# A change to a kernel

A Trainium2 kernel in raw Bass. Each change is traced through the code before it is run; then its result is given, and at the end why.

## The inputs

From the reference program:

~~~python
kernel_name = 'mk_flamingo_gated_d4_seqx_r8_f17b95'
~~~

The reference program's inputs, by name, type and shape:

~~~text
x: float32 [16, 64, 128]
ctx_1024: float32 [16, 64, 128]
mask_BxS_ff1: float32 [16, 64]
mask_BxS2_ik0: int32 [16, 64]
g_xattn: float32 [4]
g_ffn: float32 [4]
L0_ffn_gate_w: float32 [8, 128]
L0_ffn_gate_b: float32 [8]
L0_ffn_w1: float32 [8, 128, 512]
L0_ffn_b1: float32 [8, 512]
L0_ffn_w2: float32 [8, 512, 128]
L0_ffn_b2: float32 [8, 128]
L1_xattn_wq: float32 [128, 128]
L1_xattn_bq: float32 [128]
L1_xattn_wk: float32 [128, 128]
L1_xattn_bk: float32 [128]
L1_xattn_wv: float32 [128, 128]
L1_xattn_bv: float32 [128]
L1_xattn_wo: float32 [128, 128]
L1_xattn_bo: float32 [128]
L1_ffn_Wg: float32 [8, 128]
L1_ffn_W1: float32 [8, 352, 128]
L1_ffn_W2: float32 [8, 128, 352]
L1_ffn_W3: float32 [8, 352, 128]
L2_xattn_Ws: float32 [128, 128]
L2_xattn_W: float32 [128, 128]
L2_xattn_w: float32 [128, 1]
L2_xattn_b: float32 [1, 128]
L2_xattn_Wcw: float32 [1, 128]
L2_xattn_bcw: float32 [1]
L2_xattn_Wcb: float32 [1, 128]
L2_xattn_bcb: float32 [1]
L2_ffn_Wg: float32 [16, 128]
L2_ffn_W1: float32 [16, 128, 128]
L2_ffn_b1: float32 [16, 128]
L2_ffn_W2: float32 [16, 128, 128]
L2_ffn_b2: float32 [16, 128]
L2_ffn_W3: float32 [16, 128, 128]
L2_ffn_b3: float32 [16, 128]
L3_xattn_W_q: float32 [128, 128]
L3_xattn_W_k: float32 [128, 128]
L3_xattn_W_v: float32 [128, 128]
L3_xattn_W_o: float32 [128, 128]
L3_ffn_shared_up: float32 [1, 128, 512]
L3_ffn_shared_down: float32 [1, 512, 128]
L3_ffn_routed_up: float32 [8, 128, 512]
L3_ffn_routed_down: float32 [8, 512, 128]
L3_ffn_router_w: float32 [128, 8]
~~~

## The kernel

This version passes the check below. Parts that the changes do not touch are left out, as marked.

~~~python
import itertools
from contextlib import ExitStack
import numpy as np
import concourse.bass as bass
from concourse import mybir
F32 = mybir.dt.float32
F32R = mybir.dt.float32r
BF16 = mybir.dt.bfloat16
I32 = mybir.dt.int32
ACT = mybir.ActivationFunctionType
ALU = mybir.AluOpType
AX = mybir.AxisListType.X
P = 128
B, S = 16, 64
T = B * S
TILES = T // P
HALF = T // 2
HT = TILES // 2
HEADS, HD = 16, 8
PAIRS = B // 2
EPS = 1e-5
# ... lines 22 to 43 stand in the diff
    "p_attn1": {"rope": (4, S), "hmask": (4,), "rmask": (2,), "abias": (7,), "attn1": (6, P), "wg0": (8,), "gb0": (8,), "mb0": (8, 5)},
    "p_rest": {"attn3": (6, P), "wg1": (8,), "wg2": (16,), "before": (4, 4), "wg3": (8,), "l2w": (2, P), "l2pad": (63,), "l2uv": (2,), "l2b": (3,),
               "perm": (P,), "mb2": (16, 2), "mb2out": (P,)},
    "p_bf16": {"ident16": (P,), "warm": (4 * P,)},
# ... lines 48 to 51 left out
def flamingo(nc, a, out):
    ctx = ExitStack()
    with ctx:
# ... lines 55 to 60 left out
        n_hi = sb("n_hi", [P, T], F32R)
        n_lo = sb("n_lo", [P, T], F32R)
# ... lines 63 to 72 left out
        work = sb("work", [P, 12 * T])
# ... lines 74 to 77 left out
        h_act = sb("h_act", [P, 2, T])
        h_hi = sb("h_hi", [P, 2, T], F32R)
        h_lo = sb("h_lo", [P, 2, T], F32R)
# ... lines 81 to 83 left out
        for name, fields in PACKS.items():
            total = sum(int(np.prod(shape)) for shape in fields.values())
            tile = sb(name, [P, total], BF16 if name == "p_bf16" else F32)
            at_col = 0
            for field, shape in fields.items():
                size = int(np.prod(shape))
# ... lines 90 to 93 left out
        ident, cen_w, tg = packed["ident"], packed["cen"], packed["gates"]
# ... lines 95 to 110 left out
        gT = sb("gT", [16, T])
# ... lines 112 to 116 left out
        ps = ctx.enter_context(nc.psum_tensor("ps", [P, 8, 512], F32))
# ... lines 118 to 122 left out
        SCB = (2, 0)
        DOTS = (6, 5)
# ... lines 125 to 128 left out
        VBANK = (6, 0)
        pairs = work[:, 0:12 * T].rearrange("p (r c) -> p r c", r=6)
        g_all = work[:, 4 * T:12 * T].rearrange("p (e t) -> p e t", e=8)
# ... lines 132 to 138 stand in the diff
            return w[:, (e % 8) * 2 * P:(e % 8 + 1) * 2 * P]
        def down2(e):
            at_col = STAGE * 2 * P + (e % 8) * P
            return w_f32[:, at_col:at_col + P]
# ... lines 143 to 148 left out
        ln = {k: sem(f"ln_{k}") for k in ("mean", "xc", "sq", "var", "eps", "rstd", "bc", "n", "hi", "lo")}
        pre = {k: sem(f"pre_{k}") for k in ("kv", "scan", "proj", "k", "v", "vcp", "txt", "txtcp", "uv", "uvcp", "uv_dram", "uv_in", "wo")}
        at = {k: sem(f"at_{k}") for k in ("q", "qT", "q_rows_lo", "q_rows_hi", "kexp", "sc", "max", "sub", "exp", "tr", "trcp", "pv", "ao", "aot", "aocp", "proj")}
        x2 = {k: sem(f"x2_{k}") for k in ("feat", "fb", "sumA", "sumB", "tanh", "dot", "soft", "exp", "wb", "tw", "d", "bc")}
        once = {k: sem(f"rt_{k}") for k in ("logit", "cur", "e", "w", "gtr", "gT", "rows")}
        mo = [{k: sem(f"m{m.layer}_{k}") for k in ["hid", "act", "h_used", "whu", "wlu", "wlu_first"] + ["mul"] * m.gated
              + (["scaled", "sel"] if m.layer == 2 else ["hi", "lo", "whd", "wld", "wld_first", "gate", "acc"]) + ["xn"] * (m.layer == 3)} for m in MOES]
        w_in = [[sem(f"w{m.layer}_in{u}") for u in range(m.slots if m.layer != 2 else 0)] for m in MOES]
        w2_up_in, w2_down_in = [sem(f"w2_up_in{u}") for u in range(STAGE)], [sem(f"w2_down_in{u}") for u in range(8)]
        g_in = [sem(f"g_in{e}") for e in range(8)]
# ... lines 159 to 165 left out
                ins.then_inc(s, 1)
                eng.wait_ge(s, count[0])
            return link
# ... lines 169 to 178 stand in the diff
            if e < first:
                eng.wait_ge(s[f"wl{part}_first"], e + 1)
            else:
# ... lines 182 to 187 stand in the diff
            return (pairs[:, g % 6].rearrange("p (f s) -> p f s", s=S), bcast(features[:, f:f + 32], 2, S), bcast(txt[:, b * S:(b + 1) * S], 1, 32))
        block = ctx.enter_context(nc.Block())
        @block.sync
        def _(sp):
            sp.dma_start(x[:, :], a["xT"]).then_inc(in_x, 16)
            sp.dma_start(packed["p_first"][:, :], a["p_first"]).then_inc(in_pack["p_first"], 16)
            sp.dma_start(ctxT[:, :], a["ctxT"]).then_inc(in_ctx, 16)
            sp.dma_start(packed["p_attn1"][:, :], a["p_attn1"]).then_inc(in_pack["p_attn1"], 16)
            sp.dma_start(packed["p_rest"][:, :], a["p_rest"]).then_inc(in_pack["p_rest"], 16)
            def load(m, e):
# ... lines 198 to 201 left out
                dst = w_f32[:, u * m.width:(u + 1) * m.width]
                src = a[f"w{m.layer}"][bass.ds(e, 1)].rearrange("e p w -> (e p) w")
                sp.dma_start(dst, src).then_inc(w_in[m.layer][u], 16)
            def load_up2(e):
                m = MOES[2]
                if e >= STAGE:
                    low_ready(sp, m, e - STAGE, "u")
                src = a["w2"][bass.ds(e, 1), :, 0:m.up].rearrange("e p w -> (e p) w")
                sp.dma_start(up2_f32(e), src).then_inc(w2_up_in[e % STAGE], 16)
# ... lines 211 to 222 stand in the diff
                    last = MOES[m.layer - 1]
                    low_ready(sp, last, last.experts - 1, "u")
                    if m.layer != 3:
                        low_ready(sp, last, last.experts - 1, "d")
                if m.layer == 2:
                    for e in range(STAGE):
                        load_up2(e)
                    for e in range(8):
                        load_down2(e)
                    for e in range(STAGE, 12):
                        load_up2(e)
# ... lines 234 to 247 stand in the diff
                        sp.wait_ge(mo[2]["h_used"], last.total)
                    load(m, e)
                if m.layer == 0:
                    sp.dma_start(packed["p_bf16"][:, :].bitcast(mybir.dt.uint16), a["p_bf16"]).then_inc(in_pack["p_bf16"], 16)
                    sp.dma_start(qmask[:, :], a["mask_rows"]).then_inc(in_pack["mask"], 16)
                for e in range(m.slots, 2 * m.slots):
                    load(m, e)
                if m.layer == 0:
                    sp.wait_ge(pre["uvcp"], 1)
                    sp.dma_start(uv_rows, uv_line[:, :]).then_inc(pre["uv_dram"], 16)
                    sp.wait_ge(pre["uv_dram"], 16)
                    for r in range(2):
                        line = bcast(uv_rows[r].rearrange("(b s) -> b s", s=S), 1, 2)
                        for q in range(4):
                            sp.dma_start(uv[32 * q:32 * q + 32, r], line).then_inc(pre["uv_in"], 16)
                sp.wait_ge(once["gT"], m.layer + 1)
                sp.dma_start(g_rows[m.layer], gT[0:m.routed, :]).then_inc(once["rows"], 16)
                sp.wait_ge(once["rows"], 16 * (m.layer + 1))
# ... lines 266 to 269 left out
            for t in range(2):
                sp.wait_ge(x_done[t], 8)
                sp.dma_start(out[:, half(t)], x[:, half(t)]).then_inc(s_out, 16)
            sp.wait_ge(s_out, 32)
        @block.tensor
        def _(pe):
# ... lines 276 to 282 left out
            def norm_var(j, t):
                pe.wait_ge(ln["sq"], 2 * j + t + 1)
                for i in range(HT):
                    c = t * HT + i
                    mm = pe.matmul(ps[:, 2 + t, i:i + 1], sq[:, c * P:(c + 1) * P], var_w[:, :], start=True, stop=True)
                mm.then_inc(ln["var"], 1)
            def norm_spread(j, t):
                pe.wait_ge(ln["rstd"], 2 * j + t + 1)
                for i in range(HT):
                    c = t * HT + i
                    mm = pe.matmul(ps[:, 4 + t, i * P:(i + 1) * P], rstd[:, c:c + 1].broadcast_to([P, P]), ident, start=True, stop=True)
                mm.then_inc(ln["bc"], 1)
            def logits(m, t):
                E = m.routed
                pe.wait_ge(ln["n"], 2 * (2 * m.layer + 1) + t + 1)
                for c in range(t * HT, (t + 1) * HT):
                    mm = pe.matmul(ps[:, 6, c * E:(c + 1) * E], n[:, c * P:(c + 1) * P], wg[m.layer], start=True, stop=True)
                mm.then_inc(once["logit"], 1)
# ... lines 301 to 329 left out
            def prepare_values(i, q, part=None):
# ... lines 331 to 333 left out
                for b in range(4 * q + 2 * (part or 0), 4 * q + (2 if part == 0 else 4)):
                    for h2 in range(2):
                        mm = pe.matmul(ps[h2 * S:(h2 + 1) * S, VBANK[i] + q % 2, (b % 4) * P:(b % 4 + 1) * P],
# ... lines 337 to 342 left out
            def prepare_weighted():
                pe.wait_ge(in_pack["p_rest"], 16)
                for t in range(2):
                    mm = pe.matmul(ps[0:2, 4 + t], l2uvpad, ctxT[:, half(t)], start=True, stop=True)
                mm.then_inc(pre["uv"], 1)
            def attention(i):
# ... lines 349 to 359 left out
                def scores(p):
# ... lines 361 to 366 left out
                    for low in range(2):
                        cols = slice(256 * low, 256 * low + 256)
                        for top in range(2):
                            rows = slice(64 * top, 64 * top + 64)
                            for b in range(2):
                                c = p * P + b * S
                                mm = pe.matmul(ps[b * S:(b + 1) * S, SCB[p % 2] + top, cols], q_rows[rows, low, c:c + S],
                                               kexp[rows, 2 * p + b], start=True, stop=True)
                    mm.then_inc(at["sc"], 1)
                def turn(p):
# ... lines 377 to 380 left out
                    for hp in range(8):
                        if hp % 4 == 0 and g:
                            pe.wait_ge(at["trcp"], 2 * g - 1 + hp // 4)
                        mm = pe.transpose(ps[:, 4 + hp // 4, (hp % 4) * P:(hp % 4 + 1) * P],
# ... lines 385 to 387 left out
                def values(p):
# ... lines 389 to 391 left out
                    for hp in range(8):
                        if hp % 4 == 0:
                            pe.wait_ge(at["trcp"], 2 * g + 1 + hp // 4)
                        for b in range(2):
                            mm = pe.matmul(ps[b * S:(b + 1) * S, 6, hp * 18:(hp + 1) * 18],
# ... lines 397 to 432 left out
            def pair_sums():
# ... lines 434 to 437 left out
                for g in range(2 * B):
# ... lines 439 to 451 left out
                    for q in range(4):
                        mm = pe.matmul(ps[32 * q:32 * q + 32, DOTS[g // B]], l2pad[:, 31 - g:63 - g],
                                       pairs[:, g % 6, q * 512:(q + 1) * 512], start=(g % B == 0), stop=(g % B == B - 1))
                    mm.then_inc(x2["dot"], 1)
                norm_var(5, 0)
                keep_busy(8, 3)
                norm_spread(5, 0)
                keep_busy(4, 3)
                for r in range(2):
# ... lines 461 to 467 stand in the diff
                def products(dst, e, lo, size, rows, hi, low, first=True, last=True):
                    passes = [(w_hi, hi), (w_hi, low), (w_lo, hi)]
                    for c, (wt, mv) in enumerate(passes):
                        for i in range(len(dst)):
                            mm = pe.matmul(dst[i], wap(wt, e, lo, size, rows), mv[i],
# ... lines 473 to 534 stand in the diff
                    for c in range(TILES):
                        mm = pe.transpose(ps[0:E, 6 + c // HT, (c % HT) * P:(c % HT + 1) * P], w[:, c], ident)
                    mm.then_inc(once["gtr"], 1)
                def out_bias():
# ... lines 539 to 548 stand in the diff
                    pe.wait_ge(ln["lo"], 2 * L + 1)
                    up(0)
                logits(m, 1)
                if L == 0:
                    prepare_weighted()
# ... lines 554 to 575 stand in the diff
            pe.wait_ge(in_pack["p_first"], 16)
            pe.wait_ge(consts, 1)
            norm(0)
# ... lines 579 to 600 left out
        def _(act):
# ... lines 602 to 604 left out
            def norm_copy(j, t):
                act.copy(xc[:, half(t)], ps[:, t]).then_inc(ln["xc"], 1)
            def norm_high(j, t):
                act.wait_ge(ln["n"], 2 * j + t + 1)
                act.copy(n_hi[:, half(t)], n[:, half(t)]).then_inc(ln["hi"], 1)
# ... lines 610 to 621 left out
                    norm_high(j, t)
            def split_hi_up(m, e):
                s, u = mo[m.layer], e % m.slots
# ... lines 625 to 647 stand in the diff
                        split_hi_down(m, e)
            def prepare_text():
                act.activation(exp_table[:, :], minus_half[:, 0:1], ACT.Exp)
                for t in range(2):
                    act.wait_ge(pre["txt"], t + 1)
                    act.copy(txt[:, half(t)], ps[:, 6 + t]).then_inc(pre["txtcp"], 1)
            def attention(i):
# ... lines 655 to 665 left out
                for p in range(PAIRS):
# ... lines 667 to 672 left out
                    for hh in range(2):
# ... lines 674 to 676 left out
                        act.copy(p_tr[:, p % 2, half(hh)], ps[:, 4 + hh]).then_inc(at["trcp"], 1)
# ... lines 678 to 690 left out
            def pair_sums():
                for t in range(2):
                    act.wait_ge(x2["feat"], t + 1)
                    act.copy(xc[:, half(t)], ps[:, FEAT[t]]).then_inc(x2["fb"], 1)
# ... lines 695 to 707 left out
                for e in range(STAGE, STAGE + 2):
                    split_hi_up(MOES[2], e)
                softmax_exp(1)
                for e in range(STAGE + 2, 8):
                    split_hi_up(MOES[2], e)
# ... lines 713 to 719 stand in the diff
                else:
# ... lines 721 to 749 stand in the diff
                    src = h_part[step % 4][0:size]
                    act.copy(h_hi[0:size, (step % 4) // 2, half(step % 2)], src).then_inc(s["hi"], 1)
# ... lines 752 to 762 stand in the diff
                        if step == 11:
                            copy_gates()
                        if step % 2 and 8 <= (step + 9) // 2 < m.experts:
                            split_hi_up(m, (step + 9) // 2)
                elif m.gated:
                    for step in range(m.total + 1):
                        if step < m.total:
                            hidden(step)
                        if step >= 1:
# ... lines 772 to 785 stand in the diff
            act.activation(diag[:, :], ctxT[:, :], ACT.Square).then_inc(pre["kv"], 1)
            norm(0)
            first_weights(MOES[0])
            norm(1)
            act.wait_ge(pre["uv"], 1)
            act.copy(uv_line[:, :], ps[0:2, 4:6].rearrange("p a c -> p (a c)")).then_inc(pre["uvcp"], 1)
# ... lines 792 to 809 left out
        def _(dve):
            link = linker(dve, dve_link)
            def norm_eps(j, t):
                dve.wait_ge(ln["var"], 2 * j + t + 1)
                dve.tensor_scalar(var_eps[:, t * HT:(t + 1) * HT], ps[:, 2 + t, 0:HT], EPS, None, ALU.add).then_inc(ln["eps"], 1)
            def norm_out(j, t):
                dve.wait_ge(ln["bc"], 2 * j + t + 1)
                dve.wait_ge(ln["xc"], 2 * j + t + 1)
                dve.tensor_tensor(n[:, half(t)], xc[:, half(t)], ps[:, 4 + t], ALU.mult).then_inc(ln["n"], 1)
            def norm_low(j, t):
                dve.wait_ge(ln["hi"], 2 * (j // 2) + t + 1)
                dve.tensor_tensor(n_lo[:, half(t)], n[:, half(t)], n_hi[:, half(t)].bitcast(F32), ALU.subtract).then_inc(ln["lo"], 1)
            def norm(j, between=None):
                for step in (norm_eps, norm_out) + (norm_low,) * (j % 2):
                    if between and step is norm_out:
                        between()
# ... lines 826 to 834 stand in the diff
            def rotate(dst, t, banks, tab, bias):
                v = dst[:, half(t)].rearrange("p (b s) -> p b s", s=S)
                tmp = ps[:, banks + 1].rearrange("p (b s) -> p b s", s=S)
                b0 = abias[:, bias:bias + 1] if bias is not None else 0.0
                b1 = abias[:, bias + 1:bias + 2] if bias is not None else 0.0
                dve.scalar_tensor_tensor(v, ps[:, banks].rearrange("p (b s) -> p b s", s=S), b0, bcast(rope[:, tab], 1, 8), ALU.add, ALU.mult)
# ... lines 841 to 845 left out
            def prepare_values(i, q):
# ... lines 847 to 850 left out
                for h2 in range(2):
                    rows = slice(64 * h2, 64 * h2 + 64)
                    src = ps[rows, VBANK[i] + q % 2].rearrange("p (b h c d) -> p (b h) c d", b=4, h=8, c=2)[:, :, h2]
                    dst = vblk[i][rows, 4 * q:4 * q + 4].rearrange("p b h (c d) -> p (b h) c d", c=2)[:, :, h2, 0:8]
                    ins = dve.tensor_copy(dst, src)
                ins.then_inc(pre["vcp"], 1)
            def attention(i):
                base = PAIRS * i
                for t in range(2):
# ... lines 860 to 862 left out
                    dve.tensor_scalar(q_rows[:, 0, half(t)], qT[:, half(t)], rmask[:, 0:1], None, ALU.mult).then_inc(at["q_rows_lo"], 1)
                def soft(p):
# ... lines 865 to 871 left out
                    dve.tensor_tensor(s_sub[:, p % 2].rearrange("p (h k) -> p h k", k=S), sc, bcast(mx[:, p % 2], 2, S),
                                      ALU.subtract).then_inc(at["sub"], 1)
                def output(p):
# ... lines 875 to 880 left out
                    dve.tensor_tensor(ao[:, p % 2].rearrange("p (h d) -> p h d", d=HD), o[:, :, 0:HD], bcast(rsum[:, p % 2], 2, HD),
                                      ALU.mult).then_inc(at["ao"], 1)
# ... lines 883 to 978 left out
            def route(m, between=lambda: None):
                E = m.routed
# ... lines 981 to 993 left out
                    link(dve.tensor_tensor(same, same, bcast(packed["before"], 1, TILES), ALU.mult))
# ... lines 995 to 1003 left out
            def weigh_chosen(m, between=lambda: None):
                s, L, E = mo[m.layer], m.layer, m.routed
                e, w, chosen = (route_view(k, E) for k in ("e", "w", "chosen"))
                dve.wait_ge(once["e"], m.layer + 1)
                total, inv = rt_m[:, 0, 0:TILES], rt_m[:, 1, 0:TILES]
# ... lines 1009 to 1014 left out
                dve.tensor_tensor(w, w, bcast(inv, 2, E), ALU.mult).then_inc(once["w"], 1)
            def split_lo(m, e, part):
                s, o = mo[m.layer], (e % m.slots) * m.width
                if m.layer == 2:
                    dve.wait_ge(s["whu"], e + 1)
                    dve.tensor_tensor(up2(w_lo, e), up2_f32(e), up2(w_hi, e).bitcast(F32), ALU.subtract).then_inc(s["wlu"], 1)
                    return
                c0, c1 = (0, m.up) if part == "u" else (m.up, m.width)
                dve.wait_ge(s[f"wh{part}"], e + 1)
                dve.tensor_tensor(w_lo[:, o + c0:o + c1], w_f32[:, o + c0:o + c1], w_hi[:, o + c0:o + c1].bitcast(F32),
# ... lines 1025 to 1069 stand in the diff
                        dve.wait_ge(s["acc"], e)
                    dve.tensor_tensor(x[:, :], x[:, :], y_g[:, e % 2], ALU.add).then_inc(s["acc"], 1)
                lg = ps[:, 6, 0:TILES * E].rearrange("p (c e) -> p c e", e=E)
                cur = route_view("cur", E)
                if L == 0:
                    dve.wait_ge(once["logit"], 2 * (m.layer + 1))
                    link(dve.tensor_tensor(route_view("lg", E), lg, bcast(gb0, 1, TILES), ALU.add))
                    lg = route_view("lg", E)
                if L != 2:
                    dve.wait_ge(once["logit"], 2 * (m.layer + 1))
# ... lines 1080 to 1092 stand in the diff
                        step = next(steps)
                        product(step)
                        if step % 2 and STAGE + step // 2 < m.experts:
                            split_lo(m, STAGE + step // 2, "u")
                    route(m, ahead)
                    weigh_chosen(m, ahead)
                    for step in steps:
                        if step < m.total:
                            product(step)
                            if step % 2 and STAGE + step // 2 < m.experts:
                                split_lo(m, STAGE + step // 2, "u")
                        if 0 <= step - 12 < m.total:
                            scale(step - 12)
# ... lines 1106 to 1112 stand in the diff
                    product(0)
                    route(m)
                    product(1)
                    weigh_chosen(m)
                    low(0)
                    for step in range(2, m.total + 1):
                        if step < m.total:
# ... lines 1120 to 1132 stand in the diff
                    for step in range(m.total):
# ... lines 1134 to 1150 stand in the diff
                        continue
                    g = g_all[:, e % 8, half(t)]
                    dve.wait_ge(g_in[e % 8], g_loads(m, e))
                    if L == 0:
                        link(dve.scalar_tensor_tensor(dst, yy, moe_bias[0][:, e, 4:5], g, ALU.add, ALU.mult))
                    else:
                        link(dve.tensor_tensor(dst, yy, g, ALU.mult))
                    dve.tensor_tensor(xh, xh, dst, ALU.add).then_inc(x_done[t], 1)
# ... lines 1159 to 1167 left out
            dve.tensor_tensor_scan(h_act[:, 1], h_act[:, 0], diag[:, :], 0.0, ALU.mult, ALU.add).then_inc(pre["scan"], 1)
# ... lines 1169 to 1177 left out
            dve.tensor_scalar(wqk1[:, 5], wqk1[:, 5], tg[:, 1:2], None, ALU.mult).then_inc(pre["wo"], 1)
# ... lines 1179 to 1183 left out
            dve.tensor_scalar(wqk3[:, 5], wqk3[:, 5], tg[:, 3:4], None, ALU.mult).then_inc(pre["wo"], 1)
# ... lines 1185 to 1202 left out
        def _(pool):
# ... lines 1204 to 1222 left out
            def expand_keys(i, q):
                src = kT[i][:, 4 * q * S:4 * (q + 1) * S].rearrange("p (b k) -> p b k", b=4)
# ... lines 1225 to 1262 left out
def constants():
# ... lines 1264 to 1277 left out
    c["before"] = np.tile(np.tril(np.ones((4, 4), np.float32), -1).reshape(1, 16), (P, 1))
# ... lines 1279 to 1336 left out
~~~

## The check

Each version is built for the chip and then run in the instruction-level simulator with its race detector on. The run must end, and the outputs must be finite and agree with the reference within bounds. A version can fail by a data race, a semaphore race, a deadlock, NaN or inf, wrong values, a read of memory that it has not written, or a refusal by the build. The simulator fills memory that was never written with NaN and refuses most reads of bytes that still belong to an earlier tile.

## Change 1, to the kernel above

~~~diff
--- before.py
+++ after.py
@@ -22,22 +22,50 @@
 DECAY = 0.9
 NEG = -1e30
 class Moe:
-    def __init__(self, layer, experts, hidden, gated, slots, topk, ahead, routed=None):
+    def __init__(self, layer, experts, hidden, gated, slots, topk, ahead, orders, routed=None):
         self.layer, self.experts, self.gated, self.slots, self.topk, self.ahead = layer, experts, gated, slots, topk, ahead
         self.routed = routed or experts
         self.hidden = hidden
         self.chunks = [(f, min(P, hidden - f)) for f in range(0, hidden, P)]
-        self.n = len(self.chunks) * (2 if gated else 1)
-        self.total = self.n * experts
         self.up = hidden * (2 if gated else 1)
         self.width = self.up + P * len(self.chunks)
-        self.gates = 2 if gated else 1
-        self.down_total = self.total + (not gated)
+        self.steps = []
+        for kind, group in orders:
+            pieces = range(len(self.chunks))
+            if kind == "halves":
+                self.steps += [(e, k, t) for t in range(2) for e in group for k in pieces]
+            elif kind == "pieces":
+                self.steps += [(e, k, t) for e in group for k in pieces for t in range(2)]
+            else:
+                self.steps += [(e, k, None) for e in group for k in pieces]
+        self.total = len(self.steps)
+        size = [2 if t is None else 1 for _, _, t in self.steps]
+        self.end = list(itertools.accumulate(size))
+        self.begin = [b - a for a, b in zip(size, self.end)]
+    def index(self, e, t=None):
+        return [i for i, s in enumerate(self.steps) if s[0] == e and (t is None or s[2] in (None, t))]
+    def done(self, e, t=None):
+        return self.index(e, t)[-1] + 1
+    def freed(self, step):
+        return len([b for b in self.begin if b < self.end[step] - 4])
+    def lag(self, e, quarters, t=None):
+        at = self.end[self.done(e, t) - 1] + quarters
+        return next((i for i, end in enumerate(self.end) if end >= at), None)
+    def last_of(self, t):
+        return max(i + 1 for i, s in enumerate(self.steps) if s[2] in (None, t))
+    def ahead_of(self, step):
+        if self.gated:
+            return min(step + self.ahead + 1, self.total)
+        return len([b for b in self.end if b <= (self.end[step] if step >= 0 else 0) + 4])
+    def who(self, step, quarters, t=None):
+        return [e for e in range(self.experts) if self.lag(e, quarters, t) == step]
+def each(*experts):
+    return [[e] for e in experts]
 MOES = [
-    Moe(0, 8, 512, False, 2, 2, 2),
-    Moe(1, 8, 352, True, 2, 2, 3),
-    Moe(2, 16, 128, True, 8, 4, 14),
-    Moe(3, 9, 512, False, 2, 2, 2, routed=8),
+    Moe(0, 8, 512, False, 2, 2, 2, [("whole", [e]) for e in range(8)]),
+    Moe(1, 8, 352, True, 2, 2, 3, [("pieces", [e]) for e in range(8)]),
+    Moe(2, 16, 128, True, 8, 4, 14, [("pieces", [e]) for e in range(16)]),
+    Moe(3, 9, 512, False, 2, 2, 2, [("whole", [e]) for e in range(9)], routed=8),
 ]
 PACKS = {
     "p_first": {"gates": (8,), "ident": (P,), "cen": (P,)},
@@ -132,7 +160,7 @@
         h_part = [h_act[:, i // 2, (i % 2) * HALF:(i % 2 + 1) * HALF] for i in range(4)]
         h_part += [y_g[:, i // 2, (i % 2) * HALF:(i % 2 + 1) * HALF] for i in range(4)]
         h_part += [spare[:, half_at:half_at + HALF] for spare in (txt, xc, sq, diag) for half_at in (0, HALF)]
-        STAGE, SPREAD_BY_PE = 4, 2
+        STAGE, SPREAD_BY_PE = 4, 4
         def up2_f32(e):
             return w_f32[:, (e % STAGE) * 2 * P:(e % STAGE + 1) * 2 * P]
         def up2(w, e):
@@ -169,10 +197,8 @@
         def half(t):
             return slice(t * HALF, (t + 1) * HALF)
         def g_loads(m, e):
-            def by_dma(o):
-                return range(SPREAD_BY_PE if o.layer == 2 else 0, o.routed)
-            before = sum(len([x for x in by_dma(o) if x % 8 == e % 8]) for o in MOES[:m.layer])
-            return 16 * (before + len([x for x in by_dma(m) if x % 8 == e % 8 and x <= e]))
+            before = sum(len(range(e % 8, o.routed, 8)) for o in MOES[:m.layer])
+            return 16 * (before + len(range(e % 8, e + 1, 8)))
         def low_ready(eng, m, e, part):
             s = mo[m.layer]
             first = STAGE if m.layer == 2 else m.slots
@@ -182,6 +208,15 @@
                 eng.wait_ge(s[f"wl{part}"], e - first + 1)
         def acc_bank(m, e):
             return 4 if m.layer == 2 else 4 + 2 * (e % 2)
+        def gates_through(m, e, t):
+            return 2 * e + t + 1 if m.gated else e + 1
+        def quarter(m, step):
+            return m.begin[step] % 4
+        def places(tile, m, step):
+            q = quarter(m, step)
+            return tile[:, q // 2] if m.steps[step][2] is None else tile[:, q // 2, half(q % 2)]
+        def halves_of(t):
+            return range(2) if t is None else [t]
         POOL_SUMS = [g for g in range(2 * B) if g % 2]
         def sum_of(g, features):
             b, f = g // 2, (g // 2) % (B // 2) * S + 32 * (g % 2)
@@ -211,12 +246,12 @@
             def load_down2(e):
                 m = MOES[2]
                 if e >= 8:
-                    sp.wait_ge(mo[2]["h_used"], 2 * (e - 7))
+                    sp.wait_ge(mo[2]["h_used"], m.done(e - 8))
                 src = a["w2"][bass.ds(e, 1), :, m.up:m.width].rearrange("e p w -> (e p) w")
                 sp.dma_start(down2(e), src).then_inc(w2_down_in[e % 8], 16)
             def spread(m, e):
-                if e >= 8 and not (m.layer == 2 and e < 8 + SPREAD_BY_PE):
-                    sp.wait_ge(mo[m.layer]["scaled"], 2 * (e - 7))
+                if e >= 8:
+                    sp.wait_ge(mo[m.layer]["scaled"], m.done(e - 8))
                 sp.dma_start(g_all[:, e % 8], g_rows[m.layer][e:e + 1, :].broadcast_to([P, T])).then_inc(g_in[e % 8], 16)
             for m in MOES:
                 if m.layer:
@@ -234,14 +269,13 @@
                     sp.wait_ge(once["gT"], 3)
                     sp.dma_start(g_rows[2], gT[0:16, :]).then_inc(once["rows"], 16)
                     sp.wait_ge(once["rows"], 16 * 3)
-                    for e in range(SPREAD_BY_PE, 8 + SPREAD_BY_PE):
+                    for e in range(8):
                         spread(m, e)
                     for e in range(12, 16):
                         load_up2(e)
                     for e in range(8, 16):
                         load_down2(e)
-                        if e + SPREAD_BY_PE < 16:
-                            spread(m, e + SPREAD_BY_PE)
+                        spread(m, e)
                     continue
                 for e in range(m.slots):
                     if m.layer == 3 and e == 1:
@@ -461,7 +495,7 @@
                     weights_out(1, r)
             def moe(m):
                 s, L = mo[m.layer], m.layer
-                N, E = m.n, m.routed
+                E = m.routed
                 def wap(w, e, lo, size, rows=P):
                     at_col = (e % m.slots) * m.width + lo
                     return w[0:rows, at_col:at_col + size]
@@ -473,62 +507,61 @@
                                            start=(first and c == 0), stop=(last and c == 2))
                     return mm
                 def up(step):
-                    e, k, sl = step // N, step % N, step % 2
-                    if k == 0:
+                    e, k, t = m.steps[step]
+                    if step == m.index(e)[0]:
                         low_ready(pe, m, e, "u")
+                    if not m.gated:
+                        if m.freed(step):
+                            pe.wait_ge(s["act"], m.freed(step))
+                        f, size = m.chunks[k]
+                        q = quarter(m, step)
+                        mm = products([ps[0:size, q + i] for i in range(len(halves_of(t)))], e, f, size, P,
+                                      [n_hi[:, half(i)] for i in halves_of(t)], [n_lo[:, half(i)] for i in halves_of(t)])
+                        mm.then_inc(s["hid"], 1)
+                        return
+                    sl = step % 2
                     if step >= 2:
-                        pe.wait_ge(s["mul" if m.gated else "act"], step - 1)
+                        pe.wait_ge(s["mul"], step - 1)
                     if L == 2:
                         for i in range(2):
                             hi, lo = (up2(w, e)[:, i * P:(i + 1) * P] for w in (w_hi, w_lo))
                             dst = ps[:, 2 * sl + i]
-                            pe.matmul(dst, hi, n_hi[:, half(k)], start=True, stop=False)
-                            pe.matmul(dst, hi, n_lo[:, half(k)], start=False, stop=False)
-                            mm = pe.matmul(dst, lo, n_hi[:, half(k)], start=False, stop=True)
+                            pe.matmul(dst, hi, n_hi[:, half(t)], start=True, stop=False)
+                            pe.matmul(dst, hi, n_lo[:, half(t)], start=False, stop=False)
+                            mm = pe.matmul(dst, lo, n_hi[:, half(t)], start=False, stop=True)
                         mm.then_inc(s["hid"], 1)
                         return
-                    if not m.gated:
-                        f, size = m.chunks[k]
-                        mm = products([ps[0:size, 2 * sl + t] for t in range(2)], e, f, size, P,
-                                      [n_hi[:, half(t)] for t in range(2)], [n_lo[:, half(t)] for t in range(2)])
-                    else:
-                        f, size = m.chunks[k // 2]
-                        t = k % 2
-                        for i in range(2):
-                            mm = products([ps[0:size, 2 * sl + i]], e, i * m.hidden + f, size, P, [n_hi[:, half(t)]], [n_lo[:, half(t)]])
+                    f, size = m.chunks[k]
+                    for i in range(2):
+                        mm = products([ps[0:size, 2 * sl + i]], e, i * m.hidden + f, size, P, [n_hi[:, half(t)]], [n_lo[:, half(t)]])
                     mm.then_inc(s["hid"], 1)
                 def down(step):
-                    e, k = step // N, step % N
+                    e, k, t = m.steps[step]
                     acc = acc_bank(m, e)
                     if L == 2:
-                        if k == 0:
+                        if step == m.index(e)[0]:
                             pe.wait_ge(w2_down_in[e % 8], 16 * (e // 8 + 1))
                         pe.wait_ge(s["scaled"], step + 1)
-                        pe.matmul(ps[:, acc + k], down2(e), h_part[step % 16], start=False, stop=(e == m.experts - 1)).then_inc(s["h_used"], 1)
+                        pe.matmul(ps[:, acc + t], down2(e), h_part[step % 16], start=False, stop=(step + 1 == m.last_of(t))).then_inc(s["h_used"], 1)
                         return
                     pe.wait_ge(s["lo"], step + 1)
-                    if k == 0:
+                    if step == m.index(e)[0]:
                         low_ready(pe, m, e, "d")
                     if L == 0 and step == 0:
                         pe.wait_ge(pre["uvcp"], 1)
-                    if k < m.gates:
+                    if step == m.index(e, t)[0]:
                         if e == 1:
                             pe.wait_ge(once["gT"], L + 1)
                         if e >= 2:
-                            pe.wait_ge(s["gate"], m.gates * (e - 2) + k + 1)
-                    ci = k // 2 if m.gated else k
-                    f, size = m.chunks[ci]
-                    ends = {"first": ci == 0, "last": ci == len(m.chunks) - 1}
+                            pe.wait_ge(s["gate"], gates_through(m, e - 2, t))
+                    f, size = m.chunks[k]
+                    ends = {"first": k == 0, "last": k == len(m.chunks) - 1}
                     if m.gated:
                         hv = [[h[0:size, (step % 4) // 2, half(step % 2)]] for h in (h_hi, h_lo)]
-                        products([ps[:, acc + k % 2]], e, m.up + ci * P, P, size, hv[0], hv[1], **ends).then_inc(s["h_used"], 1)
-                        return
-                    hv = [[h[0:size, step % 2, half(t)] for t in range(2)] for h in (h_hi, h_lo)]
-                    if step == m.total - 1:
-                        for t in range(2):
-                            products([ps[:, acc + t]], e, m.up + ci * P, P, size, [hv[0][t]], [hv[1][t]], **ends).then_inc(s["h_used"], 1)
                     else:
-                        products([ps[:, acc + t] for t in range(2)], e, m.up + ci * P, P, size, hv[0], hv[1], **ends).then_inc(s["h_used"], 1)
+                        q = quarter(m, step)
+                        hv = [[h[0:size, (q + i) // 2, half((q + i) % 2)] for i in range(len(halves_of(t)))] for h in (h_hi, h_lo)]
+                    products([ps[:, acc + i] for i in halves_of(t)], e, m.up + k * P, P, size, hv[0], hv[1], **ends).then_inc(s["h_used"], 1)
                 def turn_gates():
                     pe.wait_ge(once["w"], L + 1)
                     w = route_view("w", E)
@@ -539,10 +572,11 @@
                     pe.wait_ge(once["gT"], L + 1)
                     for t in range(2):
                         pe.matmul(ps[:, 4 + t], packed["mb2out"][0:E, :], gT[0:E, half(t)], start=True, stop=False)
-                def spread_gate(e, t):
-                    if e:
-                        pe.wait_ge(s["scaled"], 2 * (e - 1) + t + 1)
-                    pe.matmul(ps[:, 6 + t], ident[0:E, e:e + 1].broadcast_to([E, P]), gT[0:E, half(t)], start=True, stop=True).then_inc(s["sel"], 1)
+                def spread_gate(step):
+                    e, _, t = m.steps[step]
+                    if step >= 2:
+                        pe.wait_ge(s["scaled"], step - 1)
+                    pe.matmul(ps[:, 6 + step % 2], ident[0:E, e:e + 1].broadcast_to([E, P]), gT[0:E, half(t)], start=True, stop=True).then_inc(s["sel"], 1)
                 if L == 0:
                     logits(m, 0)
                 if m.gated:
@@ -554,22 +588,22 @@
                 pe.wait_ge(ln["lo"], 2 * L + 2)
                 if not m.gated:
                     up(0)
-                for step in range(1, m.ahead):
+                for step in range(1, m.ahead_of(-1)):
                     up(step)
                     if L == 2 and step == 11:
                         turn_gates()
                 if L == 2:
                     out_bias()
-                    for t in range(2):
-                        spread_gate(0, t)
+                    for step in range(2):
+                        spread_gate(step)
                 for step in range(m.total):
-                    if step + m.ahead < m.total:
-                        up(step + m.ahead)
+                    for later in range(m.ahead_of(step - 1), m.ahead_of(step)):
+                        up(later)
                     if L == 1 and step == 0:
                         turn_gates()
                     down(step)
-                    if L == 2 and step + 2 < 2 * SPREAD_BY_PE:
-                        spread_gate((step + 2) // 2, step % 2)
+                    if L == 2 and step + 2 < SPREAD_BY_PE:
+                        spread_gate(step + 2)
                     if not m.gated and step == 0:
                         turn_gates()
             pe.wait_ge(in_x, 16)
@@ -625,23 +659,23 @@
                 if m.layer == 2:
                     act.wait_ge(w2_up_in[e % STAGE], 16 * (e // STAGE + 1))
                     if e >= 8:
-                        act.wait_ge(s["hid"], 2 * (e - 7))
+                        act.wait_ge(s["hid"], m.done(e - 8))
                     act.copy(up2(w_hi, e), up2_f32(e)).then_inc(s["whu"], 1)
                     return
                 act.wait_ge(w_in[m.layer][u], 16 * (e // m.slots + 1))
                 if e >= m.slots:
-                    act.wait_ge(s["hid"], m.n * (e - m.slots + 1))
+                    act.wait_ge(s["hid"], m.done(e - m.slots))
                 o = u * m.width
                 act.copy(w_hi[:, o:o + m.up], w_f32[:, o:o + m.up]).then_inc(s["whu"], 1)
             def split_hi_down(m, e):
                 s, u = mo[m.layer], e % m.slots
                 if e >= m.slots:
-                    act.wait_ge(s["h_used"], m.n * (e - m.slots + 1))
+                    act.wait_ge(s["h_used"], m.done(e - m.slots))
                 o = u * m.width
                 act.copy(w_hi[:, o + m.up:o + m.width], w_f32[:, o + m.up:o + m.width]).then_inc(s["whd"], 1)
             def first_weights(m):
                 if m.layer:
-                    act.wait_ge(mo[m.layer - 1]["h_used"], MOES[m.layer - 1].down_total)
+                    act.wait_ge(mo[m.layer - 1]["h_used"], MOES[m.layer - 1].total)
                 for e in range(STAGE if m.layer == 2 else m.slots):
                     split_hi_up(m, e)
                     if m.layer != 2:
@@ -713,7 +747,7 @@
                 weights_tanh(1)
             def moe(m):
                 s, L = mo[m.layer], m.layer
-                N, E = m.n, m.routed
+                E = m.routed
                 if L == 2:
                     act.wait_ge(once["logit"], 2 * (m.layer + 1))
                     act.activation(route_view("e", E), ps[:, 6, 0:TILES * E].rearrange("p (c e) -> p c e", e=E), ACT.Sigmoid).then_inc(once["e"], 1)
@@ -721,29 +755,30 @@
                     act.wait_ge(once["cur"], (1, 2, 0, 3)[m.layer])
                     act.activation(route_view("e", E), route_view("cur", E), ACT.Exp).then_inc(once["e"], 1)
                 def hidden(step):
-                    e, k, sl = step // N, step % N, step % 2
+                    e, k, t = m.steps[step]
                     act.wait_ge(s["hid"], step + 1)
                     if not m.gated:
-                        if step >= 2:
-                            act.wait_ge(s["lo"], step - 1)
+                        if m.freed(step):
+                            act.wait_ge(s["lo"], m.freed(step))
+                        q = quarter(m, step)
+                        src = ps[:, q] if t is not None else ps[:, q:q + 2].rearrange("p a c -> p (a c)")
                         kw = {"bias": moe_bias[0][:, e, k:k + 1]} if L == 0 else {}
-                        act.activation(h_act[:, sl], ps[:, 2 * sl:2 * sl + 2].rearrange("p a c -> p (a c)"), ACT.Gelu, **kw).then_inc(s["act"], 1)
+                        act.activation(places(h_act, m, step), src, ACT.Gelu, **kw).then_inc(s["act"], 1)
                         return
                     parts = 16 if L == 2 else 4
                     if step >= parts:
                         act.wait_ge(s["h_used" if L == 2 else "lo"], step - parts + 1)
-                    size = m.chunks[k // 2][1]
+                    size = m.chunks[k][1]
                     kw = {"bias": moe_bias[2][:, e, 0:1]} if L == 2 else {}
-                    act.activation(h_part[step % parts][0:size], ps[0:size, 2 * sl], ACT.Silu, **kw).then_inc(s["act"], 1)
+                    act.activation(h_part[step % parts][0:size], ps[0:size, 2 * (step % 2)], ACT.Silu, **kw).then_inc(s["act"], 1)
                 def high(step):
                     if not m.gated:
-                        sl = step % 2
                         act.wait_ge(s["act"], step + 1)
-                        if step >= 2:
-                            act.wait_ge(s["h_used"], step - 1)
-                        act.copy(h_hi[:, sl], h_act[:, sl]).then_inc(s["hi"], 1)
+                        if m.freed(step):
+                            act.wait_ge(s["h_used"], m.freed(step))
+                        act.copy(places(h_hi, m, step), places(h_act, m, step)).then_inc(s["hi"], 1)
                         return
-                    size = m.chunks[step % N // 2][1]
+                    size = m.chunks[m.steps[step][1]][1]
                     act.wait_ge(s["mul"], step + 1)
                     if step >= 4:
                         act.wait_ge(s["h_used"], step - 3)
@@ -752,11 +787,11 @@
                 def copy_gates():
                     act.wait_ge(once["gtr"], L + 1)
                     act.copy(gT[0:E, :], ps[0:E, 6:8].rearrange("p a c -> p (a c)")).then_inc(once["gT"], 1)
-                def next_weights(step, up_at, down_at):
-                    for at_step, split in ((up_at, split_hi_up), (down_at, split_hi_down)):
-                        e = (step - at_step) // N + m.slots
-                        if (step - at_step) % N == 0 and m.slots <= e < m.experts:
-                            split(m, e)
+                def next_weights(step, up_after, down_after):
+                    for after, split in ((up_after, split_hi_up), (down_after, split_hi_down)):
+                        for e in m.who(step, after):
+                            if e + m.slots < m.experts:
+                                split(m, e + m.slots)
                 if L == 2:
                     for step in range(m.total):
                         hidden(step)
@@ -772,14 +807,14 @@
                             high(step - 1)
                         if step == 4:
                             copy_gates()
-                        next_weights(step, N, N + 3)
+                        next_weights(step, 1, 4)
                 else:
                     for step in range(m.total):
                         hidden(step)
                         high(step)
                         if step == 2:
                             copy_gates()
-                        next_weights(step, N - 1, N + 1)
+                        next_weights(step, 0, 4)
             act.wait_ge(in_pack["p_first"], 16)
             act.activation(tg, tg, ACT.Tanh).then_inc(tg_ready, 1)
             act.wait_ge(in_ctx, 16)
@@ -826,9 +861,9 @@
                     for t in range(2):
                         step(j, t)
             def norm_rest(j):
-                norm_eps(j, 1)
                 if j != 5:
                     norm_out(j, 0)
+                norm_eps(j, 1)
                 norm_low(j, 0)
                 norm_out(j, 1)
                 norm_low(j, 1)
@@ -1025,45 +1060,45 @@
                                   ALU.subtract).then_inc(s[f"wl{part}"], 1)
             def moe(m):
                 s, L = mo[m.layer], m.layer
-                N, E = m.n, m.routed
+                E = m.routed
                 parts = 16 if L == 2 else 4
                 def product(step):
-                    e, sl, size = step // N, step % 2, m.chunks[step % N // 2][1]
+                    e, k, _ = m.steps[step]
+                    sl, size = step % 2, m.chunks[k][1]
                     h = h_part[step % parts][0:size]
                     dve.wait_ge(s["act"], step + 1)
                     b3 = moe_bias[2][:, e, 1:2] if L == 2 else 0.0
                     dve.scalar_tensor_tensor(h, ps[0:size, 2 * sl + 1], b3, h, ALU.add, ALU.mult).then_inc(s["mul"], 1)
                 def scale(step):
-                    e, h = step // N, h_part[step % parts]
+                    (e, _, t), h = m.steps[step], h_part[step % parts]
                     dve.wait_ge(s["mul"], step + 1)
-                    if e < SPREAD_BY_PE:
+                    if step < SPREAD_BY_PE:
                         dve.wait_ge(s["sel"], step + 1)
                         dve.tensor_tensor(h, h, ps[:, 6 + step % 2], ALU.mult).then_inc(s["scaled"], 1)
                         return
                     dve.wait_ge(g_in[e % 8], g_loads(m, e))
-                    dve.tensor_tensor(h, h, g_all[:, e % 8, half(step % 2)], ALU.mult).then_inc(s["scaled"], 1)
+                    dve.tensor_tensor(h, h, g_all[:, e % 8, half(t)], ALU.mult).then_inc(s["scaled"], 1)
                 def low(step):
                     dve.wait_ge(s["hi"], step + 1)
                     if m.gated:
-                        size = m.chunks[step % N // 2][1]
-                        at_slot = (slice(0, size), (step % 4) // 2, half(step % 2))
+                        size = m.chunks[m.steps[step][1]][1]
+                        hi, lo = (h[0:size, (step % 4) // 2, half(step % 2)] for h in (h_hi, h_lo))
                         src = h_part[step % parts][0:size]
                     else:
-                        at_slot = (slice(0, P), step % 2)
-                        src = h_act[:, step % 2]
-                    dve.tensor_tensor(h_lo[at_slot], src, h_hi[at_slot].bitcast(F32), ALU.subtract).then_inc(s["lo"], 1)
+                        hi, lo, src = (places(h, m, step) for h in (h_hi, h_lo, h_act))
+                    dve.tensor_tensor(lo, src, hi.bitcast(F32), ALU.subtract).then_inc(s["lo"], 1)
                 def gate(e, t=None):
                     acc, toks = acc_bank(m, e), slice(0, T) if t is None else half(t)
                     yy = ps[:, acc:acc + 2].rearrange("p a c -> p (a c)") if t is None else ps[:, acc + t]
                     dst, g = y_g[:, e % 2, toks], g_all[:, e % 8, toks]
-                    dve.wait_ge(s["h_used"], N * (e + 1) if t is None else N * e + N - 1 + t)
+                    dve.wait_ge(s["h_used"], m.done(e, t))
                     dve.wait_ge(g_in[e % 8], g_loads(m, e))
                     if L == 0:
                         dve.scalar_tensor_tensor(dst, yy, moe_bias[0][:, e, 4:5], g, ALU.add, ALU.mult).then_inc(s["gate"], 1)
                     else:
                         dve.tensor_tensor(dst, yy, g, ALU.mult).then_inc(s["gate"], 1)
                 def accumulate(e):
-                    dve.wait_ge(s["gate"], m.gates * (e + 1))
+                    dve.wait_ge(s["gate"], gates_through(m, e, 1))
                     if L == 3 and e == 0:
                         dve.wait_ge(s["xn"], 1)
                     if e:
@@ -1080,13 +1115,11 @@
                     link(dve.tensor_reduce(rt_m[:, 3, 0:TILES], lg, AX, ALU.max))
                     dve.tensor_tensor(cur, lg, bcast(rt_m[:, 3, 0:TILES], 2, E), ALU.subtract).then_inc(once["cur"], 1)
                     dve.wait_ge(once["cur"], (1, 2, 0, 3)[L])
-                def at_expert(step, first):
-                    return (step - first) // N if step >= first and (step - first) % N == 0 else None
-                def next_weights(step, up_at, down_at):
-                    for at_step, part in ((up_at, "u"), (down_at, "d")):
-                        e = at_expert(step, at_step)
-                        if e is not None and e + m.slots < m.experts:
-                            split_lo(m, e + m.slots, part)
+                def next_weights(step, up_after, down_after):
+                    for after, part in ((up_after, "u"), (down_after, "d")):
+                        for e in m.who(step, after):
+                            if e + m.slots < m.experts:
+                                split_lo(m, e + m.slots, part)
                 if L == 2:
                     steps = itertools.count()
                     def ahead():
@@ -1106,7 +1139,7 @@
                         if step == m.total + 11:
                             break
                     for t in range(2):
-                        dve.wait_ge(s["h_used"], m.total - 1 + t)
+                        dve.wait_ge(s["h_used"], m.last_of(t))
                         dve.tensor_tensor(x[:, half(t)], ps[:, 4 + t], x[:, half(t)], ALU.add).then_inc(x_done[t], 1)
                     return
                 if m.gated:
@@ -1120,13 +1153,13 @@
                             product(step)
                         low(step - 1)
                         for t in range(2):
-                            e = at_expert(step, N + 3 + t)
-                            if e is not None and e < m.experts - 1:
-                                gate(e, t)
-                        e = at_expert(step, N + 5)
-                        if e is not None and e < m.experts - 1:
-                            accumulate(e)
-                        next_weights(step, N + 1, N + 4)
+                            for e in m.who(step, 5, t):
+                                if e < m.experts - 1:
+                                    gate(e, t)
+                        for e in m.who(step, 6):
+                            if e < m.experts - 1:
+                                accumulate(e)
+                        next_weights(step, 2, 5)
                 else:
                     route(m)
                     weigh_chosen(m)
@@ -1134,17 +1167,17 @@
                         low(step)
                         if L == 3 and step == 1:
                             dve.scalar_tensor_tensor(x[:, :], n[:, :], tg[:, 7:8], x[:, :], ALU.mult, ALU.add).then_inc(s["xn"], 1)
-                        e = at_expert(step, N + 1)
-                        if e is not None and e < m.experts - 1:
-                            gate(e)
-                        e = at_expert(step, N + 2)
-                        if e is not None and e < m.experts - 1:
-                            accumulate(e)
-                        next_weights(step, N, N + 3)
+                        for e in m.who(step, 4):
+                            if e < m.experts - 1:
+                                gate(e)
+                        for e in m.who(step, 6):
+                            if e < m.experts - 1:
+                                accumulate(e)
+                        next_weights(step, 2, 8)
                 e = m.experts - 1
                 dve.wait_ge(s["acc"], e)
                 for t in range(2):
-                    dve.wait_ge(s["h_used"], m.down_total - 1 + t)
+                    dve.wait_ge(s["h_used"], m.last_of(t))
                     yy, xh, dst = ps[:, acc_bank(m, e) + t], x[:, half(t)], y_g[:, e % 2, half(t)]
                     if e >= E:
                         dve.scalar_tensor_tensor(xh, yy, tg[:, 4 + L:5 + L], xh, ALU.mult, ALU.add).then_inc(x_done[t], 1)
~~~

### Trace

1. Hunks in order.
- `Moe`: step tables (`steps`, `begin`, `end`, `freed`, `lag`, `ahead_of`, `who`) replace `n`, `gates`, `down_total`.
- `SPREAD_BY_PE` 2 to 4, now counted in steps; `g_loads` counts every routed expert; new helpers `gates_through`, `quarter`, `places`, `halves_of`.
- SP: `load_down2` and `spread` wait on `m.done(e - 8)`; layer 2 spreads experts 0..15 into `g_all`, formerly 2..15.
- PE: `up`, `down`, `spread_gate` and the main loop use the tables; the last ungated `down` is no longer split in two.
- ACT: weight splits, `hidden`, `high`, `next_weights`.
- DVE: `norm_rest` reordered; `product`, `scale`, `low`, `gate`, `accumulate` and the final waits use the tables.

2. Ungated tables (layers 0 and 3, "whole", four chunks). `begin` = 0,2,4..., `end` = 2,4,6.... `freed(step)` counts `b < 2*step - 2`: 0 at steps 0 and 1, 1 at step 2, 30 at step 31. The old wait was `step - 1` from step 2, so the values agree. `quarter` alternates 0 and 2: `ps[:, q:q + 2]` gives banks 0-1 or 2-3, and `places` gives `h_act[:, 0]` or `[:, 1]`, the old slots.

3. Does PE look ahead equally far? Ungated `ahead_of(-1)` counts ends <= 4, which is 2, so the prologue issues `up(1)`. At step 0 the range is 2..3, giving `up(2)`; at step 29 it gives `up(31)`; at 30 it is empty. Gated `ahead_of(step)` is `min(step + ahead + 1, total)`, giving `up(step + ahead)`. Both match the removed code.

4. Lagged work, ungated. ACT 0 and 4 quarters give steps 4e+3 and 4e+5 (old N-1, N+1). DVE gate 4 gives 4e+5, accumulate 6 gives 4e+6, weights 2 and 8 give 4e+4 and 4e+7. All equal the old offsets. Expert 6 gates at 29 and accumulates at 30, inside 32 steps.

5. Lagged work, layer 1: 352 makes chunks 128, 128, 96, so six steps an expert. ACT 1 and 4 give 6e+6 and 6e+9. Gate halves: `done(e,0)` = 6e+5 and `done(e,1)` = 6e+6, plus 5, land on 6e+9 and 6e+10. Accumulate lands on 6e+11, weights on 6e+7 and 6e+10. Expert 6 accumulates at 47, within the loop. `gates_through(m, e - 2, t)` is 2(e-2)+t+1, the old value. Nothing is skipped.

6. Could the lost second `h_used` of the last ungated step hang a waiter? The total is now 32 for layer 0 and 36 for layer 3. `first_weights` waits `MOES[m.layer - 1].total`, and the final loop waits `m.last_of(t)`, equal to total for both halves. The increment sits on the last matmul, and the Trainium skill's TensorE page says matmuls complete in program order, so both banks are done. No printed waiter needs 33 or 37.

7. `norm_rest`: `norm_out(j, 0)` now precedes `norm_eps(j, 1)`. It waits `ln["bc"]` and `ln["xc"]` at 2j+1. `norm_spread(j, 0)` waits `rstd` at 2j+1, coming from the half-0 chain. Would ACT or PE need half 1's eps first? The ACT sequence at lines 610 to 621 is left out, so that order cannot be settled. In the printed PE sequence for j = 5, `norm_spread(5, 0)` stands right after `norm_var(5, 0)`, with no half-1 dependency. Banks are distinct: `norm_out` reads 4, `norm_eps` half 1 reads 3. No printed line makes a cycle.

8. Layer 2 PE arithmetic. `spread_gate(step)` waits `scaled >= step - 1` from step 2; the old value for e=1 was t+1, the same. It is issued for steps 0..3, and `scale` takes `sel` for `step < 4`, so experts 0 and 1 still use banks 6 and 7. The stop flag: `last_of(0)` = 31 and `last_of(1)` = 32, so steps 30 and 31 stop.

9. Layer 2 gate rows in `g_all`. SP now runs `for e in range(8): spread(m, e)`, so experts 0 and 1 write slots 0 and 1. Formerly those slots were first filled in this layer by experts 8 and 9. Later `spread(m, 8)` writes slot 0 again and `spread(m, 9)` slot 1. What orders DMA 0 before DMA 8?

10. `spread` for e=8 waits `scaled >= m.done(0)` = 2. Steps 0 and 1 in `scale` take the branch `if step < SPREAD_BY_PE:`, wait only `mul` and `sel`, read PSUM 6 and 7, and return before `dve.wait_ge(g_in[e % 8], g_loads(m, e))`. So `scaled` at 2 says nothing of `g_in[0]`. For e=9, `scaled >= 4` covers steps 2 and 3, again through `sel` only. For e=10, `scaled >= 6` includes step 4, which waits `g_in[2]`; from there the chain is sound.

11. Is there another path? Between the two, SP runs `load_up2(12..15)`, waiting on `wlu` up to expert 11: DVE issues that split at step 15, with scales 0..2 behind it, none waiting on `g_in`. `load_down2(8)` waits `h_used >= 2`, from downs whose waits are `w2_down_in` and `scaled`. `load_down2(9)` waits `h_used >= 4`, likewise. `spread` 1..7 carry no wait. The first layer-2 wait on `g_in[0]` is DVE's for expert 8, value 16*(2+2) = 64, which needs both DMAs and so comes after both are issued.

12. Does the common SP queue order them? The Trainium skill's DMA page says a later descriptor's completion guarantees only that the earlier one has finished reading, not writing, and asks for a wait on the first DMA's completion semaphore. No such wait exists, so both broadcasts write 128 partitions of `g_all[:, 0]` unordered; the same holds for `g_all[:, 1]`. The DVE wait for 64 ensures both landed, but not which lands last.

13. Semaphore side: no wait asks for the intermediate 48 on `g_in[0]`, so no wait is met by mixed increments. Layer 3 expects 16*(1+1+2+1) = 80, and the loads total that. Counts close; the memory order does not.

14. Weighing: the tables reproduce the old schedule in every trip checked, and the `norm_rest` order shows no printed cycle. The unordered pair of writes into slots 0 and 1 exists on every schedule as a missing ordering, even where timing would usually let the early DMA land first. The forecast is a data race between `spread(m, 0)` and `spread(m, 8)`; the remaining doubt is whether the detector counts one queue's DMAs as ordered.

Verdict before the run: it fails with a data race (chance of passing: 24 in 100).

### Result

The version failed with a data race.

~~~text
RaceCondition: Single-core race (core 0)
WRITE(work) without proper synchronization with prior op WRITE(work) that updates g_in0 to 48, but this WRITE only waited on g_in0 >= 32. Both are SDMA packets (numbered per (queue, engine) ring, over the whole run, in the order their producers registered them): prior is packets on HWDGE queue of SP (qSPDynamicHW) engines 0,1,2,3,4,5,6,7,8,9,10,11,12,13,14,15 (#71 on engine 0); current is packets on HWDGE queue of SP (qSPDynamicHW) engines 0,1,2,3,4,5,6,7,8,9,10,11,12,13,14,15 (#84 on engine 0): same ring (engine 0), but no packet from #71 up to (not including) #84 carries DMB or WB, and a bit [cut]
Prior Instruction I-167 :  SP DMACopy wait:S[rt_rows]>=48 out=[dt.float32@work_set+4096:[[12288, 128], [1, 1024]]] in=[dt.float32@g_rows2_set:[[0, 128], [1, 1024]]] queue=qSPDynamicHW mode=Copy oob_is_err=True cce_op=AluOpType.bypass single_packet=False ant_dge_precooked=True  update:S[g_in0]+=16
Current Instruction I-186 :  SP DMACopy wait:S[m2_scaled]>=2 out=[dt.float32@work_set+4096:[[12288, 128], [1, 1024]]] in=[dt.float32@g_rows2_set+8192:[[0, 128], [1, 1024]]] queue=qSPDynamicHW mode=Copy oob_is_err=True cce_op=AluOpType.bypass single_packet=False ant_dge_precooked=True  update:S[g_in0]+=16
~~~

## Trying a fix

Steps 9 to 12 found it: I-167 is `spread(m, 0)`, raising `g_in0` to 48, and I-186 is `spread(m, 8)`, behind `m2_scaled` >= 2 and only `g_in0` >= 32. `spread` must await the slot's previous load; one wait also mends slot 1. The message is cut.

~~~diff
--- before.py
+++ after.py
@@ -253,4 +253,5 @@
                 if e >= 8:
                     sp.wait_ge(mo[m.layer]["scaled"], m.done(e - 8))
+                    sp.wait_ge(g_in[e % 8], g_loads(m, e) - 16)
                 sp.dma_start(g_all[:, e % 8], g_rows[m.layer][e:e + 1, :].broadcast_to([P, T])).then_inc(g_in[e % 8], 16)
             for m in MOES:
~~~

For expert 8 the wait is 64 - 16 = 48, the full count after `spread(m, 0)`; expert 9 gets the same on slot 1. For experts 10 to 15 DVE has already awaited that count. The awaited DMAs are issued earlier on SP and need nothing later, so no cycle arises. Loads and totals stay unchanged. What remains is a fault later in layer 2 or in layer 3 that the race hid; the tables traced match the old schedule. Chance of passing: 90 in 100.

The patched version passed the check.

The patched version passed, not run on a chip: the wait for 48 on slot 0, and its like on slot 1, cures the missing order. The change is kept whole; SP gives up issuing experts 8 and 9 before the earlier loads land, and experts 10 to 15 gain no new order. Not loading experts 0 and 1 in layer 2, with `g_loads` counting to match, would be another place. The `norm_rest` hunk was not tested alone.

## Why change 1 failed

The deciding rule is on the Trainium skill's DMA page: one queue does not order the writes of two DMAs; the completion semaphore does.

The kernel before the change started at `range(SPREAD_BY_PE, 8 + SPREAD_BY_PE)` with `SPREAD_BY_PE` at 2, so slots 0 and 1 got one load each in layer 2 and had no second write to order.

On a chip a late expert 0 row could replace expert 8's.

The trace in hindsight. The forecast was right, by the real cause. Steps 10 and 12 decided it: `scaled` at 2 comes through `sel`, and the shared queue gives no write order.

Step 7 is false in "stands right after `norm_var(5, 0)`": `keep_busy(8, 3)` stands between. Its conclusion about half 1 does not depend on that. The j = 5 sequence does not test the swap, since `norm_rest` skips `norm_out(j, 0)` for j = 5. Step 7 also left the ACT order open, on left-out lines; the patched version passes with the same `norm_rest`, which settles it for this check.

Step 3's "at 30 it is empty" holds for layer 0 only: layer 3 has 36 steps and issues `up(32)` at step 30, as the removed code did. The counts 30, 32, 36, 47, 64 and 80 hold on recount. The doubt in step 14, whether the detector takes one queue's DMAs as ordered, is settled: it does not order their writes. The pair on slot 1 in step 12 is not named by the message; the patched version orders it.

To carry over. When a change adds an earlier DMA into a reused slot, check that the wait guarding the next load implies that the earlier load has landed; a consumer count does not show that if the consumer took its data from elsewhere and never waited for the load.
